# A change to a kernel

A Trainium2 kernel in raw Bass. Each change is traced through the code before it is run; then its result is given, and at the end why.

## The inputs

From the reference program:

~~~python
kernel_name = 'mk_prb_d1_jaxref_r4_6372e9'
_drawn_inputs = setup_inputs
def setup_inputs(seed: int=0):
    np.random.seed(seed)
    _w = jnp.asarray
    def _L0_attn_setup():
        import jax, jax.numpy as jnp
        import numpy as np
        EMBED_DIM = 256
        NUM_HEADS = 16
        HEAD_DIM = EMBED_DIM // NUM_HEADS
        NUM_FEATS = 64
        YAT_EPS = 0.1
        BATCH = 4
        SEQ = 1024
        def _spherical_features(x, projection):
            x_norm = x / (jnp.linalg.norm(x, axis=-1, keepdims=True) + 1e-08)
            proj = jnp.einsum('bhsd,hfd->bhsf', x_norm, projection)
            return jax.nn.relu(proj) + YAT_EPS
        key = jax.random.key(seed)
        ks = jax.random.split(key, 6)
        s = 1.0 / np.sqrt(EMBED_DIM)
        return {'x': jax.random.normal(ks[0], (BATCH, SEQ, EMBED_DIM), jnp.float32), 'Wq': jax.random.normal(ks[1], (EMBED_DIM, EMBED_DIM), jnp.float32) * s, 'bq': jnp.zeros((EMBED_DIM,), jnp.float32), 'Wk': jax.random.normal(ks[2], (EMBED_DIM, EMBED_DIM), jnp.float32) * s, 'bk': jnp.zeros((EMBED_DIM,), jnp.float32), 'Wv': jax.random.normal(ks[3], (EMBED_DIM, EMBED_DIM), jnp.float32) * s, 'bv': jnp.zeros((EMBED_DIM,), jnp.float32), 'Wo': jax.random.normal(ks[4], (EMBED_DIM, EMBED_DIM), jnp.float32) * s, 'bo': jnp.zeros((EMBED_DIM,), jnp.float32), 'projection': jax.random.normal(ks[5], (NUM_HEADS, NUM_FEATS, HEAD_DIM), jnp.float32)}
    _L0_attn_in = _L0_attn_setup()
    def _L0_ffn_setup():
        import jax, jax.numpy as jnp
        import numpy as np
        NUM_EXPERTS = 8
        TOP_K = 2
        CAP_RATIO = 1.25
        INIT_STD = 0.02
        key = jax.random.key(seed)
        k1, k2, k3, k4 = jax.random.split(key, 4)
        B, T, H, F = (4, 512, 256, 1024)
        x = jax.random.normal(k1, (B, T, H), jnp.float32)
        router_w = jax.random.normal(k2, (NUM_EXPERTS, H), jnp.float32) * INIT_STD
        w1 = jax.random.normal(k3, (NUM_EXPERTS, H, F), jnp.float32) * INIT_STD
        w2 = jax.random.normal(k4, (NUM_EXPERTS, F, H), jnp.float32) * INIT_STD
        return {'x': x, 'router_w': router_w, 'w1': w1, 'w2': w2}
    _L0_ffn_in = _L0_ffn_setup()
    _d = {'L0_attn_x': _L0_attn_in['x'], 'L0_attn_Wq': _L0_attn_in['Wq'], 'L0_attn_bq': _L0_attn_in['bq'], 'L0_attn_Wk': _L0_attn_in['Wk'], 'L0_attn_bk': _L0_attn_in['bk'], 'L0_attn_Wv': _L0_attn_in['Wv'], 'L0_attn_bv': _L0_attn_in['bv'], 'L0_attn_Wo': _L0_attn_in['Wo'], 'L0_attn_bo': _L0_attn_in['bo'], 'L0_attn_projection': _L0_attn_in['projection'], 'L0_ffn_router_w': _L0_ffn_in['router_w'], 'L0_ffn_w1': _L0_ffn_in['w1'], 'L0_ffn_w2': _L0_ffn_in['w2']}
    _x0 = _d['L0_attn_x']
    _d['L0_attn_x'] = jax.random.normal(jax.random.fold_in(jax.random.key(seed), 1), (8, 1024, 256), dtype=_x0.dtype)
    del _x0
    return _d
def setup_inputs(seed=0):
    import zlib
    import numpy as np
    out = dict(_drawn_inputs(seed))
    spreads = {'L0_attn_bq': (0.0, 0.8),
     'L0_attn_bk': (0.0, 0.8),
     'L0_attn_bv': (0.0, 0.1),
     'L0_attn_bo': (0.0, 0.1)}
    factors = {'L0_attn_Wq': 5.889, 'L0_attn_Wk': 5.289, 'L0_attn_Wv': 2.89, 'L0_attn_projection': 8.0}
    for name, (base, spread) in spreads.items():
        noise = np.random.default_rng([zlib.crc32(name.encode()), seed]).standard_normal(out[name].shape)
        drawn = base * np.exp(spread * noise) if base else spread * noise
        out[name] = jnp.asarray(drawn.astype(out[name].dtype))
    for name, factor in factors.items():
        out[name] = (out[name] * factor).astype(out[name].dtype)
    return out
~~~

## The kernel

This version passes the check below. Parts that the changes do not touch are left out, as marked.

~~~python
from contextlib import ExitStack
import concourse.bass as bass
from concourse import mybir
P = 128
B, S, D = 8, 1024, 256
H, HD, F = 16, 16, 64
E, TOPK, FF = 8, 2, 1024
N = B * S
CAP = int(1.25 * N * TOPK / E) + 1
NT = S // P
HT = NT // 2
HS = HT * P
KC = D // P
PAIRS = H // 2
KVW = 2 * (HD + 1)
WCOLS = 3 * D + E
TS = 256
# ... lines 18 to 22 left out
GRP = 8
# ... lines 24 to 28 left out
W_SCALE = 16.0
R_SCALE = 256.0
# ... lines 31 to 34 left out
F32, F16, I32, U32 = mybir.dt.float32, mybir.dt.float16, mybir.dt.int32, mybir.dt.uint32
# ... lines 36 to 38 left out
PASSES = ((0, 0), (0, 1), (1, 0))
LANES = ((0, 1), (2, 3))
def prep(*names):
    return [("prep", n) for n in names]
# ... lines 43 to 50 stand in the diff
NTH = {use: n + 1 for part in (PREP, TAIL) for n, use in enumerate(part)}
# ... lines 52 to 58 stand in the diff
def reads(use, b):
    same = [u for u in (PREP if use[0] == "prep" else TAIL) if reader(u[1]) == reader(use[1])]
    return b * len(same) + same.index(use) + 1
SEQ = ([(u[0], u[1], 0) for u in PREP]
       + [(u[0], u[1], b + (u[0] == "prep")) for b in range(B - 1) for u in BODY]
# ... lines 64 to 68 left out
class Chain:
    def __init__(self, sem, per):
        self.sem, self.per = sem, per
    def start(self, eng, b):
        self.eng, self.base, self.n = eng, b * self.per, 0
    def step(self, ins):
        self.n += 1
        ins.then_inc(self.sem, 1)
    def wait(self):
        self.eng.wait_ge(self.sem, self.base + self.n)
    def link(self, ins):
        self.step(ins)
        self.wait()
    def end(self):
        assert self.n == self.per, (self.n, self.per)
def moe_attention(nc, x, Wq, bq, Wk, bk, Wv, bv, Wo, bo, proj_t, router_t, w1, w2, out):
# ... lines 85 to 87 left out
    meta = nc.dram_tensor("slot_table", [META_ROWS, 2], I32, kind="Internal").ap()
    wsplit = nc.dram_tensor("experts_split", [E, P, 4, 2, 1024], F16, kind="Internal").ap()
    with ExitStack() as ctx:
        def sb(name, shape, dt):
            return ctx.enter_context(nc.sbuf_tensor(name, shape, dt))
        def sem(name):
            return ctx.enter_context(nc.semaphore(name))
        bank = [ctx.enter_context(nc.psum_tensor(f"bank{i}", [P, 512], F32)) for i in range(8)]
        small = [bank[0], bank[1], bank[6]]
        big = bank[2:6]
        kvbank = bank[7]
        w_hl = sb("w_hl", [P, 2, KC, WCOLS], F16)
        wo_hl = sb("wo_hl", [P, 2, KC, D], F16)
        p_hl = sb("p_hl", [P, 2, KC, 512], F16)
        ident16 = sb("ident16", [P, P], F16)
        ident32 = sb("ident32", [P, P], F32)
        tri = sb("tri", [P, P], F16)
        ones16 = sb("ones16", [P, P], F16)
        cfeat = sb("cfeat", [P, P], F32)
        hsel = sb("hsel", [P, 32], F32)
        iota_e = sb("iota_e", [P, E], F32)
        iota_i = sb("iota_i", [P, 256], I32)
# ... lines 110 to 117 stand in the diff
        xg = sb("xg", [P, XR, 2, 2 * D], F16)
        AREA = 16384 + 166528 + 3072
        EXPERT = 4 * 2 * 1024
        area = sb("area", [P, AREA // 4], F32)
        cursor = [EXPERT // 2]
        def view(shape, dt):
            n = 1
            for k in shape:
                n *= k
            words = n * (2 if dt == F16 else 4) // 4
            a = area[:, cursor[0]:cursor[0] + words]
            cursor[0] += words
            assert cursor[0] * 4 <= AREA, cursor[0] * 4
            if dt != F32:
                a = a.bitcast(dt)
            names = "abcd"[:len(shape)]
            if len(shape) > 1:
                a = a.rearrange(f"p ({' '.join(names)}) -> p {' '.join(names)}", **dict(zip(names, shape)))
            return a
        x_in = [view([HT, D], F32) for _ in range(2)]
# ... lines 138 to 144 stand in the diff
        v32 = view([NT, D + E], F32)
        vp = view([NT, H, 32], F32)
        vsum = view([H, HD + 1], F32)
# ... lines 148 to 151 left out
        rq = view([PAIRS, 2, HS], F16)
        kvt = view([256], F32)
        cs_b = view([H, HD + 1], F32)
# ... lines 155 to 160 stand in the diff
        norm = view([2, HT, 4, 8], F32)
        rn = view([HT, 2, 8], F32)
        nd = view([HT, H, HD + 1], F32)
        dn = view([HT, H], F32)
        o_hl = view([HT, 2, D], F16)
        oT = view([HT, 2 * KC, P], F16)
        osb = [view([2, D], F32) for _ in range(2)]
        w_raw = [view([1024], F32) for _ in range(2)]
        w_st = [view([2, 1024], F16) for _ in range(2)]
        bn = view([NT, 6], F32)
        mv = view([NT, 2], F32)
        va = view([NT], F32)
        vy = view([NT], F32)
# ... lines 174 to 179 stand in the diff
        mx = view([NT, 8], F32)
        mi = view([NT, 8], U32)
        ix = view([2, NT], F32)
        oh = view([2, NT, E], F32)
        m16 = view([NT + 1, E], F16)
# ... lines 185 to 195 left out
        vtmp = view([4, D], F32)
        stage = rq.rearrange("p a b c -> p (a b c)").bitcast(F32)
# ... lines 198 to 205 stand in the diff
        dump_i = oh.bitcast(I32)[:, :, 0, :]
        we = area[:, 0:E * EXPERT // 2].bitcast(F16)
        cursor[0] = E * EXPERT // 2
        moe_xT = [view([2 * KC, TS], F16) for _ in range(XT)]
        h32 = [view([2, TS], F32) for _ in range(4)]
# ... lines 211 to 217 stand in the diff
        w_ready = sem("w_ready")
        zero_stored = sem("zero_stored")
        norm_guess = sem("norm_guess")
        pool_norm = sem("pool_norm")
        norm_ready = sem("norm_ready")
# ... lines 223 to 233 left out
        prep_filled, attn_filled = sem("prep_filled"), sem("attn_filled")
        prep_read, attn_read = sem("prep_read"), sem("attn_read")
        prep_taken, attn_taken = sem("prep_taken"), sem("attn_taken")
# ... lines 237 to 243 stand in the diff
        vsum_ready = sem("vsum_ready")
        feat_filled = sem("feat_filled")
# ... lines 246 to 262 left out
        dve_prep, dve_attn, dve_table = sem("dve_prep"), sem("dve_attn"), sem("dve_table")
# ... lines 264 to 274 left out
        def small_ap(phase, part, name, b, eng=None):
            i, before = small_use((part, name), b)
            if eng is not None and before is not None:
                use = before[0:2]
                eng.wait_ge(read[use[0], reader(use[1])], reads(use, before[2]))
            return small[i]
        def nth(part, name, b):
            return b * PER[part] + NTH[(part, name)]
        def wait_read(eng, part, name, b, wait=None):
            (wait or (lambda e, s_, v_: e.wait_ge(s_, v_)))(eng, read[part, reader(name)], reads((part, name), b))
# ... lines 285 to 319 left out
        def sp_turn(sp, b, phase, x_next=True):
# ... lines 321 to 350 left out
        def _(sp):
            for half in range(2):
                sp.dma_start(x_in[half], xrows[half * HS:(half + 1) * HS, :].rearrange("(t p) d -> p t d", p=P)) \
                    .then_inc(x_loaded[half], 16)
            for n, w in enumerate((Wq, Wk, Wv)):
# ... lines 356 to 362 stand in the diff
                             allow_slow_non_contiguous=True).then_inc(weights_loaded, 16)
            sp.wait_ge(proj_zeroed, 1)
            per_head = proj_t.rearrange("(m l) d f -> l d m f", m=KC)
            for l in range(H // KC):
                sp.dma_start(raw_p[l * HD:(l + 1) * HD, :, l * F:(l + 1) * F], per_head[l]).then_inc(proj_loaded, 16)
# ... lines 368 to 383 stand in the diff
            sp_turn(sp, B - 2, "body", x_next=False)
            for n in range(2):
                sp.wait_ge(w_out[n], 16 * 2 * (E - 1))
            for e in range(E):
                if e == 1:
# ... lines 389 to 391 left out
                    wait_read(sp, "attn", "out3", B - 1)
# ... lines 393 to 405 left out
        def w_high(act, e, c, first=False):
# ... lines 407 to 409 left out
            nc.scalar.activation(w_raw[c % 2], w_raw[c % 2], ACT.Copy, scale=R_SCALE).then_inc(w_scaled, 1)
            hold(act, w_scaled, e * 4 + c + 1)
# ... lines 412 to 429 stand in the diff
                act.wait_ge(feat_filled, b * FEAT_USES + n + 1)
                if j == 0 and g >= 2:
                    act.wait_ge(kv_tile_done, b * NT + 2 * (g - 1))
                nc.scalar.activation(rk[g % 2][:, :, :, j * P:(j + 1) * P],
                                     big[j][:, :].rearrange("p (t m f) -> p t m f", t=2, m=KC), ACT.Relu).then_inc(feat_relu, 1)
        def q_relu(act, b, half):
            for p_ in range(PAIRS):
                n = 2 * NT + half * PAIRS + p_
                act.wait_ge(feat_filled, b * FEAT_USES + n + 1)
                nc.scalar.activation(rq[:, p_, 0, :], big[n % BIG_BANKS][:, :], ACT.Relu).then_inc(feat_relu, 1)
        def take(act, phase, part, name, b):
            act.wait_ge(filled[part], nth(part, name, b))
            return small_ap(phase, part, name, b)
        def xn_high(act, b, half, first=False):
# ... lines 444 to 446 left out
            nc.scalar.copy(xhl[half][:, :, 0, :], xn).then_inc(xn_split, 1)
        def xT_copy(act, phase, b, half):
            for j in range(2):
                src = f16(take(act, phase, "prep", f"xT{2 * half + j}", b)).rearrange("p (t c q) -> p c t q", t=2, c=4)
                dst = xT[half].rearrange("p c (t q) -> p c t q", q=P)[:, :, 2 * j:2 * j + 2, :]
# ... lines 452 to 457 stand in the diff
                wait_read(act, "attn", f"out{2 * half + 1}", b - 1)
            for t in range(HT):
                n = half * HT + t
                ins = nc.scalar.activation(resid[:, n, :], x_in[half][:, t, :], ACT.Identity, bias=shift[:, n:n + 1],
# ... lines 462 to 470 stand in the diff
            nc.scalar.copy(o_hl.rearrange("p t l (h d) -> p l t h d", h=H)[:, 0], nd[:, :, :, 0:HD]).then_inc(o_high, 1)
        def oT_copy(act, phase, b, half):
            for j in range(2):
                src = f16(take(act, phase, "attn", f"oT{2 * half + j}", b)).rearrange("p (t c q) -> p t c q", t=2, c=4)
                nc.scalar.copy(oT[:, 2 * j:2 * j + 2], src).then_inc(attn_taken, 1)
        def act_turn(act, b, phase, first=False):
# ... lines 477 to 481 left out
            nc.scalar.activation(eg, dl, ACT.Exp, scale=1.0 / R_SCALE).then_inc(gate_exp, 1)
# ... lines 483 to 499 left out
            act.wait_ge(attn_filled, nth("attn", f"ab{HT - 1}", b))
# ... lines 501 to 508 left out
            if body:
# ... lines 510 to 515 stand in the diff
                v_copy(act, phase, b + 1, 3)
            if body:
# ... lines 518 to 525 left out
        def silu(act, t, u, first):
            for j in range(4):
# ... lines 528 to 530 left out
                nc.scalar.activation(h32[j].rearrange("p a b -> p (a b)"), big[j][:, :], ACT.Silu,
                                     scale=1.0 / R_SCALE).then_inc(mh_silu, 1)
        def y_scale(act, t, u, first):
# ... lines 534 to 537 left out
            for a in range(2):
                nc.scalar.activation(y_sb[u % 2][:, a, :], yb[:, a * D:(a + 1) * D], ACT.Copy,
                                     scale=mt[:, u % GRP, a, 1:2].bitcast(F32)).then_inc(my_read, 1)
        @block.scalar
        def _(act):
# ... lines 543 to 547 left out
            qk_read_half(act, 0, 0, 0, 2)
            xT_copy(act, "first", 0, 1)
# ... lines 550 to 555 stand in the diff
            v_copy(act, "first", 0, HT)
            v_copy(act, "first", 0, HT + 1)
# ... lines 558 to 562 left out
            wait_read(act, "attn", "out3", B - 1)
# ... lines 564 to 576 left out
        def qk_project(pe, b, half, first):
            for n in range(4):
# ... lines 579 to 585 stand in the diff
                    wait_read(pe, "prep", f"xT{2 * half + 1}", b)
                for i, (wl, xl) in enumerate(PASSES):
                    for k in range(KC):
                        c0 = side * D + m * P
                        mm = nc.tensor.matmul(big[n][:, :], w_hl[:, wl, k, c0:c0 + P], xT[half][:, xl * KC + k, :],
                                              start=(i == 0 and k == 0), stop=(i == 2 and k == KC - 1))
                mm.then_inc(qk_filled, 1)
        def x_transpose(pe, phase, b, half):
            pe.wait_ge(xl_split, b * 2 + half + 1)
            for j in range(2):
# ... lines 596 to 598 left out
                for tl in range(2):
                    for hl in range(2):
                        for k in range(KC):
                            mm = nc.tensor.transpose(dst[:, tl, hl * KC + k, :],
                                                     xhl[half][:, 2 * j + tl, hl, k * P:(k + 1) * P], ident16[:, :])
                mm.then_inc(prep_filled, 1)
        def v_project(pe, phase, b, t):
            half, tl = t // HT, t % HT
            dst = small_ap(phase, "prep", f"v{t}", b, pe)
            for i, (xl, wl) in enumerate(PASSES):
# ... lines 609 to 625 stand in the diff
                pe.wait_ge(qk_split, b * QK_USES + g // 2 * 4 + 4)
            for lanes in LANES:
# ... lines 628 to 634 stand in the diff
                    tok = ((2 * g + tl) % HT) * P
                    for m in range(KC):
                        c = (tl * KC + m) * P
                        for i, (kl, pl) in enumerate(PASSES):
                            for j in lanes:
                                rows_ = slice(32 * j, 32 * j + 32)
                                mm = nc.tensor.matmul(big[j][:, c:c + P], k_hl[g // 2][rows_, m, kl, tok:tok + P],
# ... lines 642 to 648 stand in the diff
            for m in range(KC):
                for s in range(2):
                    for j in range(4):
                        h = 8 * m + 2 * j + s
                        c = 2 * m + s
                        mm = nc.tensor.matmul(kvbank[32 * j:32 * j + 32, c * F:(c + 1) * F], vp[:, t, h, :],
                                              rk[t // 2 % 2][:, t % 2, m, (2 * j + s) * F:(2 * j + s + 1) * F],
                                              start=(t == 0 and c == 0), stop=(t == NT - 1), skip_group_check=True)
            mm.then_inc(kv_tile_done, 1)
        def q_features(pe, b, half, m):
            for lanes in LANES:
                for j in lanes:
                    n = 2 * NT + half * PAIRS + m * 4 + j
                    if half == 0 and m == 0:
                        pe.wait_ge(feat_relu, b * FEAT_USES + n - BIG_BANKS + 1)
                    else:
                        pe.wait_ge(qf_split, b * QF_USES + n - 2 * NT - BIG_BANKS + 1)
                for i, (pl, ql) in enumerate(PASSES):
                    for j in lanes:
# ... lines 668 to 670 left out
                        if i == 2:
                            mm.then_inc(feat_filled, 1)
        def attend(pe, phase, b, t):
# ... lines 674 to 678 left out
            for p_ in range(PAIRS):
                for i, (rl, kl) in enumerate(PASSES):
                    mm = nc.tensor.matmul(dst[:, p_ * KVW:(p_ + 1) * KVW], rq[:, p_, rl, tl * P:(tl + 1) * P],
                                          kv_hl[:, kl, p_, :], start=(i == 0), stop=(i == 2))
            mm.then_inc(attn_filled, 1)
        def o_transpose(pe, phase, b, half):
            for j in range(2):
# ... lines 686 to 688 left out
                for tl in range(2):
                    for hl in range(2):
                        for m in range(KC):
                            mm = nc.tensor.transpose(dst[:, tl, hl * KC + m, :],
                                                     o_hl[:, 2 * j + tl, hl, m * P:(m + 1) * P], ident16[:, :])
                mm.then_inc(attn_filled, 1)
        def o_project(pe, phase, b, half):
# ... lines 696 to 701 stand in the diff
                        for m in range(KC):
                            mm = nc.tensor.matmul(dst[:, tl * D:(tl + 1) * D], oT[:, 2 * j + tl, ol * KC + m, :],
                                                  wo_hl[:, wl, m, :], start=False,
                                              stop=(tl == 1 and i == 2 and m == KC - 1))
                mm.then_inc(attn_filled, 1)
        def count_ranks(pe, phase, b):
# ... lines 708 to 711 left out
            for s in range(1, NT + 1):
                mm = nc.tensor.matmul(dst[:, s * E:(NT + 1) * E], ones16[:, :], m16f[:, 0:(NT + 1 - s) * E],
                                      start=False, stop=(s == NT), skip_group_check=True)
            mm.then_inc(attn_filled, 1)
# ... lines 716 to 764 left out
        def v_and_squares(pe, phase, b, half, attended=None):
            v_project(pe, phase, b, half * HT)
            v_project(pe, phase, b, half * HT + 1)
            if attended is not None:
# ... lines 769 to 778 stand in the diff
            pe.wait_ge(rows_turned[t % XT], (t // XT + 1) * 32)
            for j in range(4):
                if not first:
                    pe.wait_ge(mh_silu, t * 4 + j - 3)
                for i2 in range(2):
                    c = 2 * j + i2
                    for i, (wl, xl) in enumerate(PASSES):
                        for k in range(KC):
                            mm = nc.tensor.matmul(
# ... lines 788 to 790 left out
                mm.then_inc(mh_filled, 1)
        def expert_out(pe, t, u, first):
# ... lines 793 to 797 left out
            for a in range(2):
                for c in range(FF // P):
                    for i, (hl, wl) in enumerate(PASSES):
                        off = (2 + c // 4) * 2048 + wl * 1024 + (c % 4) * D
                        mm = nc.tensor.matmul(yb[:, a * D:(a + 1) * D], hT[u % 2][:, c, hl, a * P:(a + 1) * P],
                                              we[:, bass.ds(e * EXPERT + off, D)],
                                              start=(c == 0 and i == 0), stop=(c == FF // P - 1 and i == 2))
            mm.then_inc(my_filled, 1)
        @block.tensor
        def _(pe):
            pe.wait_ge(pool_first, 20)
            x_transpose(pe, "first", 0, 0)
# ... lines 810 to 820 stand in the diff
            pe_turn(pe, B - 1, "tail")
            wait_read(pe, "attn", "out3", B - 1)
# ... lines 823 to 834 left out
        def w_low(pool, e, c):
            hold(pool, w_hi, e * 4 + c + 1)
            nc.gpsimd.tensor_tensor(w_st[c % 2][:, 1, :], w_raw[c % 2], w_st[c % 2][:, 0, :], ALU.subtract).then_inc(w_lo, 1)
        def x_low(pool, b, half):
            hold(pool, xn_split, b * 2 + half + 1)
            nc.gpsimd.tensor_tensor(xhl[half][:, :, 1, :], xn, xhl[half][:, :, 0, :], ALU.subtract).then_inc(xl_split, 1)
        def v_total(pool, b):
            wait_read(pool, "prep", "v7", b, hold)
            nc.gpsimd.tensor_tensor(vtmp, v32[:, 0:4, 0:D], v32[:, 4:8, 0:D], ALU.add).then_inc(pool_prep, 1)
            hold(pool, pool_prep, b * 2 + 1)
            nc.gpsimd.tensor_tensor(vtmp[:, 0:2, :], vtmp[:, 0:2, :], vtmp[:, 2:4, :], ALU.add).then_inc(pool_prep, 1)
            hold(pool, pool_prep, b * 2 + 2)
            nc.gpsimd.tensor_tensor(vsum[:, :, 0:HD], vtmp[:, 0, :].rearrange("p (h d) -> p h d", h=H),
                                    vtmp[:, 1, :].rearrange("p (h d) -> p h d", h=H), ALU.add).then_inc(vsum_ready, 1)
        def norm_refine(pool, b, half):
            g = nc.gpsimd
            steps = [(b * 2 + half) * 13]
            def link(ins, apart=False):
                ins.then_inc(pool_norm, 1)
                steps[0] += 1
                if apart:
                    hold(pool, pool_norm, steps[0])
                else:
                    pool.wait_ge(pool_norm, steps[0])
            hold(pool, norm_guess, b * 2 + half + 1)
            for _ in range(3):
                link(g.tensor_tensor(nu, nsq, ny, ALU.mult))
                link(g.tensor_tensor(nu, nu, ny, ALU.mult), apart=True)
# ... lines 863 to 869 stand in the diff
                k, t = n // NT, n % NT
                nc.gpsimd.indirect_dma_start(meta, bass.IndirectOffsetOnAxis(slot_i[:, k, t:t + 1], 0),
                                             rec[:, k, t, :], None).then_inc(meta_stored, 16)
        def pool_turn(pool, b, phase):
# ... lines 874 to 878 left out
            if not body:
                scatter(pool, b)
                w_low(pool, b, 2)
                w_low(pool, b, 3)
                return
# ... lines 884 to 896 stand in the diff
            ch = Chain(pool_first, 20)
            ch.start(pool, 0)
            ch.step(g.memset(clear, 0))
            ch.step(g.memset(zero_rows, 0.0))
# ... lines 901 to 985 left out
        def rsqrt_guess(ch, y, a, u, ready=None):
# ... lines 987 to 992 left out
        def rsqrt(ch, y, a, u):
            rsqrt_guess(ch, y, a, u)
            for _ in range(3):
# ... lines 996 to 1002 stand in the diff
            for t in range(NT):
                chp.step(v.bn_stats(bn[:, t, :], x_in[t // HT][:, t % HT, :]))
            hold(dve, dve_prep, chp.base + chp.n)
            for t in range(NT):
                chp.step(v.bn_aggr(mv[:, t, :], bn[:, t, :]))
        def row_factors(dve):
            chp.wait()
            chp.link(v.tensor_scalar(va, mv[:, :, 1], 1e-5, None, ALU.add))
            rsqrt(chp, vy, va, vu)
            v.tensor_scalar(grow, vy, 1.0, None, ALU.add).then_inc(resid_scales, 1)
            v.scalar_tensor_tensor(shift, mv[:, :, 0], -1.0, vy, ALU.mult, ALU.mult).then_inc(resid_scales, 1)
        def normalise_rows(dve, b, half, first=False):
# ... lines 1015 to 1023 left out
        def drain(dve, phase, part, name, b):
            dve.wait_ge(filled[part], nth(part, name, b))
            return small_ap(phase, part, name, b)
        def qk_halves(dve, b, half, n0=0, n1=4):
# ... lines 1028 to 1040 stand in the diff
            wait_read(dve, "prep", f"v{half * 4 + 3}", b)
            dst = vp[:, ts]
            rnf = rn.rearrange("p t g e -> p t (g e)").unsqueeze(3)
            dve.wait_ge(norm_ready, b * 2 + half + 1)
            ch.link(v.reciprocal(rn, norm[:, half, :, 2:4, :]))
            ch.step(v.tensor_copy(dst[:, :, :, HD:HD + 1], rnf))
            v.tensor_tensor(dst[:, :, :, 0:HD], v32[:, ts, 0:D].rearrange("p t (h d) -> p t h d", d=HD),
                            rnf.broadcast_to([P, HT, H, HD]), ALU.mult).then_inc(vp_ready, 1)
        def choose(dve, b):
            wait_read(dve, "prep", "v7", b, hold)
# ... lines 1051 to 1053 left out
            cha.wait()
            v.tensor_tensor(dl, mx[:, :, 1], mx[:, :, 0], ALU.subtract).then_inc(gate_in, 1)
            for t in range(NT):
                cha.step(v.max_index(mi[:, t, :], mx[:, t, :], lg[:, t, :]))
            cha.wait()
# ... lines 1059 to 1062 left out
            v.tensor_tensor(m16[:, 0:NT, :], oh[:, 0], oh[:, 1], ALU.add).then_inc(masks_ready, 1)
# ... lines 1064 to 1107 left out
        def constant_part(dve, b, half):
# ... lines 1109 to 1112 left out
            for t in range(HT):
                ins = v.tensor_tensor(nd[:, t], norm[:, half, t, 0:2, :].rearrange("p g e -> p (g e)").unsqueeze(2)
# ... lines 1115 to 1143 left out
        def dve_turn(dve, b, phase, first=False):
# ... lines 1145 to 1202 left out
            def take(*shape):
                n = 1
                for k in shape:
                    n *= k
                a = tb[0:1, at[0]:at[0] + n]
                at[0] += n
                if len(shape) == 2:
                    a = a.rearrange("p (a b) -> p a b", a=shape[0])
                return a
# ... lines 1212 to 1236 left out
        def hidden_split(dve, t, u):
            for j in range(4):
                dve.wait_ge(mh_silu, t * 4 + j + 1)
                v.tensor_scalar(hT[u % 2][:, 2 * j:2 * j + 2, 0, :], h32[j], H_SCALE, None, ALU.mult).then_inc(mh_step, 1)
                dve.wait_ge(mh_step, t * 4 + j + 1)
                v.scalar_tensor_tensor(hT[u % 2][:, 2 * j:2 * j + 2, 1, :], h32[j], H_SCALE, hT[u % 2][:, 2 * j:2 * j + 2, 0, :],
                                       ALU.mult, ALU.subtract).then_inc(mh_split, 1)
        @block.vector
        def _(dve):
# ... lines 1246 to 1248 left out
            ch.step(v.memset(carry[:, :], 0.0))
            ch.step(v.memset(m16[:, NT, :], 0.0))
            chp.start(dve, 0)
            row_sums(dve, 0)
# ... lines 1253 to 1262 stand in the diff
            for n, (c, scale) in enumerate(columns):
                ins = v.scalar_tensor_tensor(w_hl[:, 1, :, c], raw_w[:, :, c], scale, w_hl[:, 0, :, c], ALU.mult, ALU.subtract)
                if n == 0:
                    ch.step(ins)
# ... lines 1267 to 1279 left out
            for n, (dst, src, scale) in enumerate(scaled):
                ins = v.scalar_tensor_tensor(dst[:, 1], src, scale, dst[:, 0], ALU.mult, ALU.subtract)
                if n == 0:
                    ch.step(ins)
            ins.then_inc(consts_ready, 1)
            for half in range(2):
                qk_halves(dve, 0, half)
                if half == 1:
# ... lines 1288 to 1293 stand in the diff
            dve_turn(dve, B - 1, "tail")
            wait_read(dve, "attn", "out3", B - 1)
# ... lines 1296 to 1327 left out
~~~

## The check

Each version is built for the chip and then run in the instruction-level simulator with its race detector on. The run must end, and the outputs must be finite and agree with the reference within bounds. A version can fail by a data race, a semaphore race, a deadlock, NaN or inf, wrong values, a read of memory that it has not written, or a refusal by the build. The simulator fills memory that was never written with NaN and refuses most reads of bytes that still belong to an earlier tile. The race detector takes semaphore waits and drains, with what follows from them, as order. Queue order serves between TensorE's matmuls and transposes, except in the row-tile case below; on another engine it does not order a compute instruction's write after an earlier compute instruction's read, whatever the distance. It also counts as data races, when nothing orders them, two engines on one PSUM bank and 32-partition quadrant, reads included; two matmuls from different row tiles of one tiling mode into one bank and quadrant; and two Pool instructions in which different Q7 cores both read or both write the same 16 partitions, the cores being counted from each operand's start partition. A wait on an engine's compute instruction covers its earlier compute instructions. Most reads of SBUF or PSUM bytes last written under another tensor's name are refused, padding included.

## Change 1, to the kernel above

~~~diff
--- before.py
+++ after.py
@@ -43,8 +43,8 @@
 def attn(*names):
     return [("attn", n) for n in names]
 BODY = (attn("rank", "vsum", "kvT") + prep("xT0", "xT1") + attn("cn", "ab0", "ab1", "ab2", "ab3") + prep("xT2", "xT3")
-        + attn("oT0", "oT1", "ab4", "ab5", "ab6", "ab7") + prep("v0", "v1", "nrm0", "v2", "v3")
-        + attn("out0", "out1", "oT2", "oT3") + prep("v4", "v5") + attn("out2", "out3") + prep("v6", "v7", "nrm1"))
+        + attn("oT0", "oT1", "ab4", "ab5", "ab6", "ab7") + prep("v0", "v1", "nrm0", "v2", "nrmT0", "v3")
+        + attn("out0", "out1", "oT2", "oT3") + prep("v4", "v5") + attn("out2", "out3") + prep("v6", "nrm1", "v7", "nrmT1"))
 PREP = [u for u in BODY if u[0] == "prep"]
 TAIL = [u for u in BODY if u[0] == "attn"]
 PER = {"prep": len(PREP), "attn": len(TAIL)}
@@ -52,7 +52,7 @@
 RANK_AT = {"body": 3, "tail": 1}
 SMALL_BANKS = 3
 BIG_BANKS = 4
-ACT_READS = {"xT0", "xT1", "xT2", "xT3", "oT0", "oT1", "oT2", "oT3", "vsum", "cn"} | {f"v{t}" for t in range(NT)}
+ACT_READS = {"xT0", "xT1", "xT2", "xT3", "oT0", "oT1", "oT2", "oT3", "nrm0", "nrm1", "vsum", "cn"} | {f"v{t}" for t in range(NT)}
 QK_USES, FEAT_USES, QF_USES = 2 * 4, 2 * NT + 2 * PAIRS, 2 * PAIRS
 def reader(name):
     return "act" if name in ACT_READS else "dve"
@@ -110,8 +110,9 @@
         tok_f = sb("tok_f", [P, NT], F32)
         dump_f = sb("dump_f", [P, 2, NT], F32)
         bqk = sb("bqk", [P, 2, KC], F32)
-        bv_hl = sb("bv_hl", [1, 2, D], F16)
-        bv_two = sb("bv_two", [2, D], F16)
+        bqk_w = sb("bqk_w", [P, 2, KC], F32)
+        bv_col = sb("bv_col", [P, KC], F32)
+        bv_hl = sb("bv_hl", [P, 2, KC], F16)
         carry = sb("carry", [P, E], F32)
         mt = sb("mt", [P, GRP, 2, 2], I32)
         tab = sb("tab", [1, 2, MT], I32)
@@ -138,7 +139,6 @@
         xn = view([HT, D], F32)
         xhl = [view([HT, 2, D], F16) for _ in range(2)]
         xT = [view([2 * KC, HS], F16) for _ in range(2)]
-        q32 = [view([HS], F32) for _ in range(3)]
         q_hl = [view([KC, 2, HS], F16) for _ in range(2)]
         k_hl = [view([KC, 2, HS], F16) for _ in range(2)]
         sq = view([2, KC, HS], F32)
@@ -155,6 +155,7 @@
         kvf = view([PAIRS, KVW], F32)
         kv_hl = view([2, PAIRS, KVW], F16)
         cn_b = view([H, HD + 1], F32)
+        nT = view([HS], F32)
         nsq = view([HT, 4, 8], F32)
         ny = view([HT, 4, 8], F32)
         nu = view([HT, 4, 8], F32)
@@ -174,6 +175,7 @@
         vu = view([NT], F32)
         grow = view([NT], F32)
         shift = view([NT], F32)
+        bo_row = view([D], F32)[0:1, :]
         bo_hl = view([2, D], F16)
         bo_two = view([2 * D], F16)
         r_ones = view([P], F16)
@@ -198,8 +200,6 @@
         raw_w = stage[:, 0:KC * WCOLS].rearrange("p (k n) -> p k n", k=KC)
         raw_o = stage[:, KC * WCOLS:KC * (WCOLS + D)].rearrange("p (k n) -> p k n", k=KC)
         raw_p = stage[:, KC * (WCOLS + D):KC * (WCOLS + D + 512)].rearrange("p (m n) -> p m n", m=KC)
-        bv_row = stage[0:1, KC * (WCOLS + D + 512):KC * (WCOLS + D + 512) + D]
-        bo_row = stage[0:1, KC * (WCOLS + D + 512) + D:KC * (WCOLS + D + 512) + 2 * D]
         clear = rk_near[:, 0].rearrange("p a b -> p (a b)").bitcast(I32)[:, 0:2 * DUMP // P]
         zero_rows = rk_near[:, 1].rearrange("p a b -> p (a b)").bitcast(F16)[:, 0:2 * D]
         tok_i = v32.bitcast(I32)[:, 0, 0:NT]
@@ -211,7 +211,7 @@
         hT = [view([FF // P, 2, TS], F16) for _ in range(2)]
         y_sb = [view([2, D], F32) for _ in range(2)]
         weights_loaded = sem("weights_loaded")
-        bias_split, bias_placed = sem("bias_split"), sem("bias_placed")
+        bias_through, bias_split, bias_placed = sem("bias_through"), sem("bias_split"), sem("bias_placed")
         proj_zeroed = sem("proj_zeroed")
         proj_loaded = sem("proj_loaded")
         consts_ready = sem("consts_ready")
@@ -237,7 +237,7 @@
         filled = {"prep": prep_filled, "attn": attn_filled}
         read = {("prep", "dve"): prep_read, ("attn", "dve"): attn_read, ("prep", "act"): prep_taken, ("attn", "act"): attn_taken}
         qk_filled = sem("qk_filled")
-        qk_read = sem("qk_read")
+        qk_high = sem("qk_high")
         qk_squared = sem("qk_squared")
         qk_split = sem("qk_split")
         vp_ready = sem("vp_ready")
@@ -356,7 +356,7 @@
                 sp.dma_start(raw_w[:, :, n * D:(n + 1) * D], w.rearrange("(k p) n -> p k n", p=P)).then_inc(weights_loaded, 16)
             sp.dma_start(raw_w[:, :, 3 * D:], router_t.rearrange("(k p) n -> p k n", p=P)).then_inc(weights_loaded, 16)
             sp.dma_start(raw_o, Wo.rearrange("(k p) n -> p k n", p=P)).then_inc(weights_loaded, 16)
-            sp.dma_start(bv_row, bv.rearrange("(a n) -> a n", a=1)).then_inc(weights_loaded, 16)
+            sp.dma_start(bv_col[:, :], bv.rearrange("(k p) -> p k", p=P), allow_slow_non_contiguous=True).then_inc(weights_loaded, 16)
             sp.dma_start(bo_row, bo.rearrange("(a n) -> a n", a=1)).then_inc(weights_loaded, 16)
             for n, v_ in enumerate((bq, bk)):
                 sp.dma_start(bqk[:, n, :], v_.rearrange("(k p) -> p k", p=P),
@@ -368,16 +368,15 @@
             sp.wait_ge(slots_cleared, 1)
             sp.dma_start(meta[0:DUMP, :].rearrange("(p a) c -> p (a c)", p=P), clear[:, 0:2 * DUMP // P]).then_inc(table_cleared, 16)
             sp.dma_start(xs[N:N + P, :], zero_rows).then_inc(zero_stored, 16)
-            sp.wait_ge(bias_split, 1)
-            for hl in range(2):
-                sp.dma_start(bv_two[hl:hl + 1, :], bv_hl[:, hl, :]).then_inc(bias_placed, 16)
-                for side in range(2):
-                    sp.dma_start(bo_two[hl:hl + 1, side * D:(side + 1) * D], bo_hl[0:1, hl, :]).then_inc(bias_placed, 16)
             sp.wait_ge(consts_ready, 1)
             for half in range(2):
                 xs_store(sp, 0, half)
                 x_load(sp, 1, half)
                 w_load(sp, 0, half)
+            sp.wait_ge(bias_split, 1)
+            for hl in range(2):
+                for side in range(2):
+                    sp.dma_start(bo_two[hl:hl + 1, side * D:(side + 1) * D], bo_hl[0:1, hl, :]).then_inc(bias_placed, 16)
             sp_turn(sp, 0, "body")
             for b in range(1, B - 2):
                 sp_turn(sp, b, "body")
@@ -412,18 +411,12 @@
             nc.scalar.activation(w_st[c % 2][:, 0, :], w_raw[c % 2], ACT.Copy).then_inc(w_hi, 1)
         def qk_read_half(act, b, half, n0=0, n1=4):
             for n in range(n0, n1):
-                t = half * 4 + n
                 side, m = n // 2, n % 2
-                act.wait_ge(qk_filled, b * QK_USES + t + 1)
-                held = half * 4 + (0, -2, -1, 1)[n]
-                if held > 0:
-                    act.wait_ge(qk_split, b * QK_USES + held)
-                elif not isinstance(b, int) or b > 0:
-                    act.wait_ge(qk_split, (b - 1) * QK_USES + QK_USES + held)
-                nc.scalar.activation(q32[n % 3], big[n % BIG_BANKS][:, :], ACT.Identity, bias=bqk[:, side, m:m + 1],
-                                     scale=1.0 / W_SCALE).then_inc(qk_read, 1)
-                act.wait_ge(qk_read, b * QK_USES + t + 1)
-                nc.scalar.activation(sq[:, side, m, :], q32[n % 3], ACT.Square).then_inc(qk_squared, 1)
+                act.wait_ge(qk_filled, b * QK_USES + half * 4 + n + 1)
+                nc.scalar.activation((q_hl, k_hl)[side][half][:, m, 0, :], big[n][:, :], ACT.Identity,
+                                     bias=bqk_w[:, side, m:m + 1]).then_inc(qk_high, 1)
+                nc.scalar.activation(sq[:, side, m, :], big[n][:, :], ACT.Square,
+                                     bias=bqk_w[:, side, m:m + 1]).then_inc(qk_squared, 1)
         def k_relu(act, b, g):
             for j in range(4):
                 n = g * 4 + j
@@ -452,6 +445,8 @@
                 nc.scalar.copy(dst, src).then_inc(prep_taken, 1)
         def v_copy(act, phase, b, t):
             nc.scalar.copy(v32[:, t, :], take(act, phase, "prep", f"v{t}", b)[:, 0:D + E]).then_inc(prep_taken, 1)
+        def squares_copy(act, phase, b, half):
+            nc.scalar.copy(nT, take(act, phase, "prep", f"nrm{half}", b)[:, :]).then_inc(prep_taken, 1)
         def resid_rows(act, b, half):
             act.wait_ge(resid_scales, b * 2 + 2)
             if b > 0:
@@ -462,9 +457,10 @@
                                            scale=grow[:, n:n + 1])
             ins.then_inc(resid_ready, 1)
         def last_copies(act, phase, b):
+            v_copy(act, phase, b, HT + 2)
+            squares_copy(act, phase, b, 1)
+            v_copy(act, phase, b, HT + 3)
             resid_rows(act, b, 0)
-            v_copy(act, phase, b, HT + 2)
-            v_copy(act, phase, b, HT + 3)
             resid_rows(act, b, 1)
         def o_hi(act, b, half):
             act.wait_ge(o_ready, b * 2 + half + 1)
@@ -510,6 +506,7 @@
                 qk_read_half(act, b + 1, 0, 2, 4)
                 v_copy(act, phase, b + 1, 0)
                 v_copy(act, phase, b + 1, 1)
+                squares_copy(act, phase, b + 1, 0)
                 v_copy(act, phase, b + 1, 2)
             o_hi(act, b, 1)
             if body:
@@ -550,6 +547,7 @@
             qk_read_half(act, 0, 0, 2, 4)
             v_copy(act, "first", 0, 0)
             v_copy(act, "first", 0, 1)
+            squares_copy(act, "first", 0, 0)
             v_copy(act, "first", 0, 2)
             v_copy(act, "first", 0, 3)
             qk_read_half(act, 0, 1)
@@ -579,7 +577,8 @@
                 t = half * 4 + n
                 side, m = n // 2, n % 2
                 if half == 1:
-                    pe.wait_ge(qk_read, b * QK_USES + n + 1)
+                    pe.wait_ge(qk_squared, b * QK_USES + n + 1)
+                    pe.wait_ge(qk_split, b * QK_USES + n + 1)
                 elif not first:
                     pe.wait_ge(qf_split, (b - 1) * QF_USES + 12 + n + 1)
                 if n == 0:
@@ -609,17 +608,18 @@
                 for k in range(KC):
                     mm = nc.tensor.matmul(dst[:, 0:D + E], xT[half][:, xl * KC + k, tl * P:(tl + 1) * P],
                                           w_hl[:, wl, k, 2 * D:], start=(i == 0 and k == 0), stop=(i == 2 and k == KC - 1))
-                    if i == 0 and k == 0:
-                        nc.tensor.matmul(dst[:, 0:D], ones16[0:2, :], bv_two[:, :], start=False, stop=False)
             mm.then_inc(prep_filled, 1)
         def square_sums(pe, phase, b, half):
             dst = small_ap(phase, "prep", f"nrm{half}", b, pe)
             pe.wait_ge(qk_squared, b * QK_USES + half * 4 + 4)
+            for g in range(4):
+                mm = nc.tensor.matmul(dst[32 * g:32 * g + 32, :], hsel[:, :], sq[:, g // 2, g % 2, :], start=True, stop=True)
+            mm.then_inc(prep_filled, 1)
+        def square_turn(pe, phase, b, half):
+            dst = small_ap(phase, "prep", f"nrmT{half}", b, pe)
+            wait_read(pe, "prep", f"nrm{half}", b)
             for t in range(HT):
-                for g in range(4):
-                    c = (t * 4 + g) * 8
-                    mm = nc.tensor.matmul(dst[:, c:c + 8], sq[:, g // 2, g % 2, t * P:(t + 1) * P], hsel[:, 0:8],
-                                          start=True, stop=True)
+                mm = nc.tensor.transpose(dst[:, t * P:(t + 1) * P], nT[:, t * P:(t + 1) * P], ident32[:, :])
             mm.then_inc(prep_filled, 1)
         def k_features(pe, b, g):
             if g % 2 == 0:
@@ -628,7 +628,8 @@
                 for j in lanes:
                     n = g * 4 + j
                     if g == 0:
-                        pe.wait_ge(qk_read, b * QK_USES + 4 + n + 1)
+                        pe.wait_ge(qk_squared, b * QK_USES + 4 + n + 1)
+                        pe.wait_ge(qk_split, b * QK_USES + 4 + n + 1)
                     else:
                         pe.wait_ge(feat_relu, b * FEAT_USES + n - BIG_BANKS + 1)
                 for tl in range(2):
@@ -642,7 +643,15 @@
                                                       p_hl[rows_, pl, m, j * P:(j + 1) * P], start=(i == 0), stop=(i == 2))
                                 if tl == 1 and m == KC - 1 and i == 2:
                                     mm.then_inc(feat_filled, 1)
+        def bias_project(pe):
+            for i, (bl, wl) in enumerate(PASSES):
+                for m in range(KC):
+                    mm = nc.tensor.matmul(kvbank[0:1, 0:D], bv_hl[:, bl, m:m + 1], wo_hl[:, wl, m, :],
+                                          start=(i == 0 and m == 0), stop=(i == 2 and m == KC - 1))
+            mm.then_inc(bias_through, 1)
         def kv_sum(pe, b, t):
+            if b == 0 and t == 0:
+                pe.wait_ge(bias_split, 1)
             pe.wait_ge(feat_relu, b * FEAT_USES + t // 2 * 4 + 4)
             if t % HT == 0:
                 pe.wait_ge(vp_ready, b * 2 + t // HT + 1)
@@ -696,6 +705,8 @@
             for j in range(2):
                 dst = small_ap(phase, "attn", f"out{2 * half + j}", b, pe)
                 wait_read(pe, "attn", f"oT{2 * half + j}", b)
+                if b == 0 and half == 0 and j == 0:
+                    pe.wait_ge(bias_placed, 16 * 4)
                 nc.tensor.matmul(dst[:, :], r_ones[0:2, :], bo_two[0:2, :], start=True, stop=False)
                 for tl in range(2):
                     for i, (ol, wl) in enumerate(PASSES):
@@ -769,10 +780,14 @@
                 o_project(pe, phase, attended, 1)
             if half == 0:
                 square_sums(pe, phase, b, half)
-            v_project(pe, phase, b, half * HT + 2)
-            v_project(pe, phase, b, half * HT + 3)
-            if half == 1:
+                v_project(pe, phase, b, 2)
+                square_turn(pe, phase, b, half)
+                v_project(pe, phase, b, 3)
+            else:
+                v_project(pe, phase, b, HT + 2)
                 square_sums(pe, phase, b, half)
+                v_project(pe, phase, b, HT + 3)
+                square_turn(pe, phase, b, half)
         def hidden(pe, t, u, first):
             e = pe.value_load(tab[0:1, 0, bass.ds(t, 1)], min_val=0, max_val=E - 1)
             hold(pe, experts_in, e * 16 + 16)
@@ -810,11 +825,11 @@
             pe.wait_ge(w_ready, 1)
             qk_project(pe, 0, 0, True)
             x_transpose(pe, "first", 0, 1)
-            pe.wait_ge(bias_placed, 16 * 6)
             v_and_squares(pe, "first", 0, 0)
             qk_project(pe, 0, 1, True)
             v_and_squares(pe, "first", 0, 1)
             pe.wait_ge(consts_ready, 1)
+            bias_project(pe)
             pe_turn(pe, 0, "body")
             for b in range(1, B - 1):
                 pe_turn(pe, b, "body")
@@ -863,7 +878,7 @@
                 link(g.tensor_scalar(nu, nu, -0.5, 1.5, ALU.mult, ALU.add))
                 link(g.tensor_tensor(ny, ny, nu, ALU.mult))
             link(g.tensor_tensor(nu, nsq, ny, ALU.mult), apart=True)
-            g.tensor_scalar(norm[:, half], nu, 1e-8, None, ALU.add).then_inc(norm_ready, 1)
+            g.tensor_scalar(norm[:, half], nu, 1e-8 * W_SCALE, None, ALU.add).then_inc(norm_ready, 1)
         def scatter(pool, b, n0=0, n1=TOPK * NT):
             pool.wait_ge(slots_ready, b + 1)
             for n in range(n0, n1):
@@ -884,13 +899,12 @@
             x_low(pool, b + 1, 1)
             w_low(pool, b, 2)
             pool.wait_ge(attn_filled, nth("attn", f"ab{NT - 1}", b))
-            scatter(pool, b, 0, 4)
+            scatter(pool, b, 0, 8)
             norm_refine(pool, b + 1, 0)
-            scatter(pool, b, 4, 12)
+            scatter(pool, b, 8, 16)
             w_low(pool, b, 3)
             norm_refine(pool, b + 1, 1)
             v_total(pool, b + 1)
-            scatter(pool, b, 12, 16)
         @block.gpsimd
         def _(pool):
             g = nc.gpsimd
@@ -996,7 +1010,7 @@
                 ch.link(v.tensor_tensor(u, a, y, ALU.mult))
                 ch.link(v.scalar_tensor_tensor(u, u, -0.5, y, ALU.mult, ALU.mult))
                 ch.link(v.scalar_tensor_tensor(y, u, 1.5, y, ALU.add, ALU.mult))
-        chp, cha = Chain(dve_prep, 28 + 2 * (3 + 4 + 1) + 2), Chain(dve_attn, 18 + 2 + 16 + 1 + 2 * (4 + 2))
+        chp, cha = Chain(dve_prep, 28 + 2 * (3 + 1) + 2), Chain(dve_attn, 18 + 2 + 16 + 1 + 2 * (4 + 2))
         def row_sums(dve, b):
             for half in range(2):
                 hold(dve, x_loaded[half], (b + 1) * 16)
@@ -1028,13 +1042,13 @@
             for n in range(n0, n1):
                 side, m = n // 2, n % 2
                 dst = (q_hl, k_hl)[side][half]
-                dve.wait_ge(qk_read, b * QK_USES + half * 4 + n + 1)
-                chp.link(v.tensor_copy(dst[:, m, 0, :], q32[n % 3]))
-                v.tensor_tensor(dst[:, m, 1, :], q32[n % 3], dst[:, m, 0, :], ALU.subtract).then_inc(qk_split, 1)
+                dve.wait_ge(qk_high, b * QK_USES + half * 4 + n + 1)
+                v.scalar_tensor_tensor(dst[:, m, 1, :], big[n][:, :], bqk_w[:, side, m:m + 1], dst[:, m, 0, :],
+                                       ALU.add, ALU.subtract).then_inc(qk_split, 1)
         def norms(dve, phase, b, half):
-            src = drain(dve, phase, "prep", f"nrm{half}", b)[:, 0:HT * 32].rearrange("p (t g c) -> p t g c", t=HT, g=4)
-            v.tensor_copy(nsq, src).then_inc(prep_read, 1)
-            wait_read(dve, "prep", f"nrm{half}", b)
+            src = drain(dve, phase, "prep", f"nrmT{half}", b)[:, :].rearrange("p (t g c) -> p t g c", t=HT, g=4)
+            v.tensor_copy(nsq, src[:, :, :, 0:8]).then_inc(prep_read, 1)
+            wait_read(dve, "prep", f"nrmT{half}", b)
             rsqrt_guess(chp, ny, nsq, nu, ready=norm_guess)
         def v_over_norm(dve, b, half, ch):
             ts = slice(half * HT, (half + 1) * HT)
@@ -1253,10 +1267,10 @@
             row_factors(dve)
             normalise_rows(dve, 0, 0, first=True)
             dve.wait_ge(weights_loaded, 16 * 9)
-            ch.link(v.tensor_scalar(bv_hl[:, 0, :], bv_row, W_SCALE, None, ALU.mult))
-            ch.link(v.tensor_scalar(bo_hl[0:1, 0, :], bo_row, W_SCALE, None, ALU.mult))
-            ch.step(v.scalar_tensor_tensor(bv_hl[:, 1, :], bv_row, W_SCALE, bv_hl[:, 0, :], ALU.mult, ALU.subtract))
-            v.scalar_tensor_tensor(bo_hl[0:1, 1, :], bo_row, W_SCALE, bo_hl[0:1, 0, :], ALU.mult, ALU.subtract).then_inc(bias_split, 1)
+            ch.step(v.tensor_scalar(bqk_w[:, :, :], bqk[:, :, :], W_SCALE, None, ALU.mult))
+            ch.step(v.tensor_scalar(bo_row, bo_row, W_SCALE, None, ALU.mult))
+            ch.link(v.tensor_scalar(bv_hl[:, 0, :], bv_col[:, :], W_SCALE, None, ALU.mult))
+            ch.step(v.scalar_tensor_tensor(bv_hl[:, 1, :], bv_col[:, :], W_SCALE, bv_hl[:, 0, :], ALU.mult, ALU.subtract))
             columns = (slice(0, 3 * D), W_SCALE), (slice(3 * D, WCOLS), R_SCALE)
             for c, scale in columns:
                 ch.link(v.tensor_scalar(w_hl[:, 0, :, c], raw_w[:, :, c], scale, None, ALU.mult))
@@ -1288,6 +1302,10 @@
                     v_over_norm(dve, 0, 0, chp)
                 norms(dve, "first", 0, half)
             chp.end()
+            dve.wait_ge(bias_through, 1)
+            ch.link(v.scalar_tensor_tensor(bo_row, kvbank[0:1, 0:D], 1.0 / R_SCALE, bo_row, ALU.mult, ALU.add))
+            ch.link(v.tensor_copy(bo_hl[0:1, 0, :], bo_row))
+            v.tensor_tensor(bo_hl[0:1, 1, :], bo_row, bo_hl[0:1, 0, :], ALU.subtract).then_inc(bias_split, 1)
             dve_turn(dve, 0, "body", first=True)
             for b in range(1, B - 1):
                 dve_turn(dve, b, "body")
~~~

### Trace

1. The hunks in order.
- `BODY` gains `nrmT0` and `nrmT1`; `nrm1` moves before `v7`. `PREP`, `PER` and `NTH` follow.
- `ACT_READS` gains `nrm0` and `nrm1`.
- SBUF: `bqk_w`, `bv_col` and a new `bv_hl` shape arrive; `bv_two` goes.
- Area: `q32` goes; `nT` and `bo_row` are added; the stage rows of the biases go.
- Semaphores: `bias_through` is added; `qk_read` becomes `qk_high`.
- SP: `bv_col` is loaded by column; the bias placement moves after the first stores and has four DMAs.
- ACT: `qk_read_half` makes two reads of `big[n]`; `squares_copy` is added and `last_copies` is reordered.
- PE: `qk_project` and `k_features` have new waits; the bias matmul leaves `v_project`; `square_sums`, `square_turn`, `bias_project`, the `kv_sum` wait and the `o_project` wait are new or changed.
- Pool: the epsilon is scaled and the scatters are regrouped.
- DVE: `chp` shortens; `qk_halves` reads `big[n]`; `norms` reads `nrmT`; bias preparation and the tail of the startup change.

2. Use order. PREP now reads xT0, xT1, xT2, xT3, v0, v1, nrm0, v2, nrmT0, v3, v4, v5, v6, nrm1, v7, nrmT1: 16 uses. PE in half 0 issues v0, v1, nrm0, v2, nrmT0, v3; in half 1 it issues v4, v5, v6, nrm1, v7, nrmT1. These agree. The ACT order v0, v1, `squares_copy`, v2, v3, then v6, nrm1, v7 in `last_copies` agrees with the ACT-read subsequence. DVE reads nrmT0 and then nrmT1, so `prep_read` reaches 1 and 2 in batch 0. Each `norms` call waits for its own count. The counts close.

3. Space. `q32` took 3*512*4 = 6144 B per partition. `nT` takes 2048 B and `bo_row` 1024 B, so the area cursor falls by 3072 B. Outside the area, `bv_hl` and `bv_two` took 1024 + 512 B and the replacements need only tens of bytes. No growth arises.

4. Startup loads. The nine increments on `weights_loaded` are Wq, Wk, Wv, router, Wo, bv, bo, bq and bk, and DVE waits for `16 * 9`. That is the full count. `bo_row` is written under `area`'s name and scaled in place by `ch.step`. The following `ch.link` waits for the chain's count, so `bo_row` is finished before its later use.

5. Bias path. Could it deadlock? PE passes `consts_ready`, runs `bias_project` and increments `bias_through`. DVE waits `bias_through` after `norms` of half 1, which needs nothing from the bias path. DVE then increments `bias_split`. SP waits for that and issues 2*2 = 4 DMAs, 64 counts, which is `16 * 4` in `o_project`. Before that wait SP does stores and loads, and its waits there need nothing from the bias path. No cycle is visible. `kvbank` is read by DVE while PE next writes it in `kv_sum` at b = 0, t = 0, after `bias_split`; that closes the bank. `1.0 / R_SCALE` removes 16*16, if `wo_hl` carries 16; the tuple that sets it is left out. The size of the `ch` chain is also left out.

6. `chp` size. Each half loses the four `chp.link` calls of `qk_halves`, and the constant falls from `3 + 4 + 1` to `3 + 1`. The two agree.

7. The norm path. `square_sums` writes four column tiles at partitions 0, 32, 64 and 96, each with 512 fp32 columns, which is one bank. ACT copies to `nT`, and `square_turn` waits for that copy through `wait_read`. Transposes write 4*128 columns, and DVE takes `src[:, :, :, 0:8]` from 32-wide groups. Is `nT` overwritten early in half 1? ACT waits for `nrm1` in `prep_filled`, a later PE increment than `nrmT0`'s, and a wait on an engine's compute instruction covers its earlier compute instructions. This closes. The fill of `hsel[:, 8:32]` is left out.

8. `qk_read_half` on ACT, first trip b = 0, half = 0, n = 0. ACT waits `qk_filled >= 1`. It issues `nc.scalar.activation((q_hl, k_hl)[side][half][:, m, 0, :], big[n][:, :], ... Identity ...).then_inc(qk_high, 1)`, which reads all of `big[0]`, 128 partitions. It then issues `nc.scalar.activation(sq[:, side, m, :], big[n][:, :], ACT.Square, ...).then_inc(qk_squared, 1)`, a second read of all of `big[0]`. `qk_high` is 1 when the first ends; the second has then still to run.

9. `qk_halves` on DVE, same trip. It issues `dve.wait_ge(qk_high, b * QK_USES + half * 4 + n + 1)`, that is `qk_high >= 1`. Next comes `v.scalar_tensor_tensor(dst[:, m, 1, :], big[n][:, :], bqk_w[...], dst[:, m, 0, :], ...)`, a read of all of `big[0]`. Is anything between this read and ACT's Square on `big[0]`? DVE has no wait on `qk_squared` here. ACT's Square has no wait on `qk_split`. The wait on `qk_high` orders DVE after the Identity only. For n = 3 of half 1, DVE waits `qk_high >= 8`, and the Square whose completion makes `qk_squared` 8 is again free.

10. Could an earlier DVE or ACT wait imply the order? The Square of use n is issued after the Identity that releases DVE, so no wait DVE made earlier can cover it. For the reverse order, ACT would have to wait for DVE's read between its two activations, and the loop prints none. The pair is unordered for every n, in every batch.

11. Does it count? The Trainium skill's PSUM page says that ScalarE and VectorE on one bank and quadrant collide, reads against reads included, and that colliding reads may return wrong data. The check counts reads too. In the old code only ACT read the `qk_project` results in `big[n]`; DVE read `q32`, in SBUF, so its wait on `qk_read` was enough. The new DVE PSUM read makes this use of the bank shared.

12. Operand legality of that DVE instruction: one PSUM tensor, one SBUF tensor and one SBUF pointer scalar, output fp16 in SBUF. The PSUM page allows one tensor input from PSUM. The build has no reason here to refuse.

13. PE reuse of the banks. `qk_project` at half 1 waits for both `qk_squared` and `qk_split` at n + 1, and `k_features` at g = 0 waits for both at 4 + n + 1. PE is therefore ordered after both readers. These waits order PE against ACT and DVE, not ACT against DVE.

14. Scale. q and k now carry 16, so the norms carry 16 and the epsilon is `1e-8 * W_SCALE`. `rn` divides k's factor out. `rq` is fp16 and its values are 16 times larger than before; even products near 24*32*16, about 12300, would be under 65504. The extreme tail is not settled by the printed lines, and it would be a later fault.

15. Weighing. The startup order, the small-bank counts, the bias route and the space all hold as far as printed. The ACT Square and the DVE subtraction on one `big[n]` have no order from the first use in the startup, before any output exists. The forecast is a data race on a PSUM bank, first met at `big[0]`; a possible fp16 overflow ranks far behind it.

Verdict before the run: it fails with a data race (chance of passing: 4 in 100).

### Result

The version failed with a data race.

~~~text
PsumBankConflict: PSUM bank conflict (core 0): DVE READ(bank2) and the earlier Activation READ(bank2) both use PSUM bank 2, partitions 0-31, and nothing orders them: the earlier instruction is Activation instruction #6 and engine DVE is only synchronized with Activation instructions through #5.
Prior Instruction I-635 : ACT Activation out=[dt.float32@area_set+15360:[[46496, 128], [1, 512]]] in=[dt.float32@bank2_set:[[512, 128], [1, 512]], dt.float32@bqk_w_set:[[4, 128], [1, 1]], 1, 0] func=ActivationFunctionType.Square  update:S[qk_squared]++1
Current Instruction I-43025 : DVE TensorScalarPtr wait:S[qk_high]>=1 out=[dt.float16@area_set+23040:[[92992, 128], [1, 512]]] in=[dt.float32@bank2_set:[[512, 128], [1, 512]], dt.float32@bqk_w_set:[[4, 128], [1, 1]], dt.float16@area_set+22528:[[92992, 128], [1, 512]]] op0=AluOpType.add reverse0=False op1=AluOpType.subtract reverse1=False apply_transpose=False is_tensor_scalar_addr=False is_scalar_tensor_tensor=True is_tensor_tensor_scan=False negate_second_output=False  update:S[qk_split]++1
~~~

## Trying a fix

Steps 8 to 11 found it: instruction I-635 is ACT's Square on `bank2`, I-43025 is DVE's subtraction released by `qk_high>=1`, which covers ACT only through #5, the Identity. DVE has to wait for the Square, whose `qk_squared` count also covers the Identity before it.

~~~diff
--- before.py
+++ after.py
@@ -1043,5 +1043,5 @@
                 side, m = n // 2, n % 2
                 dst = (q_hl, k_hl)[side][half]
-                dve.wait_ge(qk_high, b * QK_USES + half * 4 + n + 1)
+                dve.wait_ge(qk_squared, b * QK_USES + half * 4 + n + 1)
                 v.scalar_tensor_tensor(dst[:, m, 1, :], big[n][:, :], bqk_w[:, side, m:m + 1], dst[:, m, 0, :],
                                        ALU.add, ALU.subtract).then_inc(qk_split, 1)
~~~

`qk_squared` rises once per use, right behind `qk_high`, so the count is unchanged and both ACT reads end before DVE reads `big[n]`. ACT waits for nothing between its two activations, so no cycle is added; PE's reuse still waits for both readers. `qk_high` merely loses its waiter. What remains is what the first fault may have hidden: the fill of `hsel[:, 8:32]`, the length of `ch`, the scale of the bias route and the fp16 range of `rq`. Chance of passing: 77 in 100.

The patched version passed the check.

The pass confirms the cause: with the wait on `qk_squared`, DVE's read of `big[n]` follows both ACT reads, so the patch cures the fault rather than quieting the check. It gives up only the overlap of the Square with DVE's read, which was the fault. By the printed lines, PE's waits on `qk_squared` in `qk_project` and `k_features` are now redundant, since `qk_split` follows it; the one in `square_sums` is still needed. The patched version was not run on a chip.

## Why change 1 failed

The deciding rule is that two engines on one PSUM bank and quadrant conflict when nothing orders them, reads included. It stands in the check's text and on the Trainium skill's PSUM page.

A chip could be harmed too, where the two reads overlap: that page measures such reads as raising `PSUM_COLLISION`, mostly with wrong data.

Before the change DVE read `q32` in SBUF, and only ACT read the bank in this use.

The trace in hindsight. Steps 8 to 11 decided it. Step 10 claimed too much: that the Square is issued after the Identity does not show that no earlier DVE wait covers it, since a DVE that lags may already have waited on later ACT work. Its "in every batch" rests on `dve_turn`, which is left out. The first use, which the message reports, needs neither claim.

Step 5 read the scale wrongly: the `bias_project` result is added to `bo_row`, which already carries `W_SCALE`, so it must still carry 16 after `1.0 / R_SCALE`. With `bv_hl` at 16 that asks for 256 in `wo_hl`; a `wo_hl` at 16 would leave the two terms at different scales. Recounted: 6144 - 2048 - 1024 = 3072 B, 16 prep uses, 4 bias DMAs for 64 counts, and four fewer `chp` links per half.

Step 5 left the `wo_hl` scale and the size of `ch` to unprinted lines; step 7 left the fill of `hsel`. Step 14 guessed magnitudes. The patched version keeps the bias route, the `nrm` path and the scaling, so these doubts did not fail the check on its inputs.

To carry over. When a change lets a second engine read a PSUM bank directly instead of an SBUF copy, check that every access the first engine makes to the same bank and quadrant, reads included, is ordered before or after the new read, and not merely the access that produces its operand.
